# A change to a kernel

A Trainium2 kernel in raw Bass. Each change is traced through the code before it is run; then its result is given, and at the end why.

## The inputs

From the reference program:

~~~python
kernel_name = 'mk_gnn_preln_d2_gnn_r8_118a41'
~~~

The reference program's inputs, by name, type and shape:

~~~text
x: float32 [12500, 128]
src: int32 [200000]
dst: int32 [200000]
edge_attr_50: float32 [200000, 50]
L0_gnn_W_rel: float32 [128, 128]
L0_gnn_W_root: float32 [128, 128]
L0_gnn_b_rel: float32 [128]
L1_gnn_We1: float32 [50, 128]
L1_gnn_be1: float32 [128]
L1_gnn_We2: float32 [128, 128]
L1_gnn_be2: float32 [128]
L1_gnn_Wn1: float32 [128, 128]
L1_gnn_bn1: float32 [128]
L1_gnn_Wn2: float32 [128, 128]
L1_gnn_bn2: float32 [128]
~~~

## The kernel

This version passes the check below.

~~~python
from contextlib import ExitStack
import concourse.bass as bass
from concourse import mybir
F32 = mybir.dt.float32
I32 = mybir.dt.int32
ALU = mybir.AluOpType
ACT = mybir.ActivationFunctionType
AX = mybir.AxisListType
P = 128
N_NODES = 12500
N_EDGES = 200000
D = 128
D_EDGE = 50
EPS = 1e-5
TB = 4
BLOCK = TB * P
N_BLOCKS = -(-N_EDGES // BLOCK)
U = 17
ITERS = N_BLOCKS // U
assert ITERS * U == N_BLOCKS
GROUPS = -(-N_NODES // BLOCK)
N_PAD = GROUPS * BLOCK
BLOCKS_PAD = 512
BASE_MAX = N_PAD - P
HALF = 9
GB = 3
G = -(-U // GB)
N_SUMS = ITERS * G
assert G % 2 == 0 and HALF % GB == 0 and U == (G - 1) * GB + 2
H_SETS = 5
assert GROUPS % H_SETS == 0
H_BY_ACT = (3, 4)
LATE = GROUPS - (ITERS - 1)
LATE_STEPS = -(-GROUPS // LATE)
assert LATE > 0 and BASE_MAX > N_NODES and LATE * LATE_STEPS - GROUPS < LATE
def build(nc, x, src_cols, dst_cols, dst_blocks, ef_blocks, w_rel_t, w_root_t, b_rel, we1, be1, we2, be2,
          wn1, bn1, wn2, bn2, out):
    h_rows = nc.dram_tensor("h_rows", (N_PAD, D), F32, kind="Internal").ap()
    h1_rows = nc.dram_tensor("h1_rows", (N_PAD, D), F32, kind="Internal").ap()
    y_rows = nc.dram_tensor("y_rows", (N_PAD, D), F32, kind="Internal").ap()
    lo_dram = nc.dram_tensor("lo_dram", (P, BLOCKS_PAD // P), I32, kind="Internal").ap()
    hi_dram = nc.dram_tensor("hi_dram", (P, BLOCKS_PAD // P), I32, kind="Internal").ap()
    def node_group(rows, g):
        return rows.rearrange("(g t p) f -> g p t f", t=TB, p=P)[bass.ds(g, 1)].rearrange("g p t f -> p (g t) f")
    with ExitStack() as ctx:
        def sb(name, shape, dt=F32):
            return ctx.enter_context(nc.sbuf_tensor(name, shape, dt))
        def bank(name):
            return ctx.enter_context(nc.psum_tensor(name, [P, TB * P], F32))
        def sem(name):
            return ctx.enter_context(nc.semaphore(name))
        agg = [sb("agg0", [P, N_PAD]), sb("agg1", [P, N_PAD])]
        rows = sb("rows", [P, U, TB, D])
        onehot = sb("onehot", [P, 2, GB * TB, P])
        idx = sb("idx", [P, U * TB], I32)
        dst_sb = sb("dst_sb", [P, N_BLOCKS, TB], I32)
        dst_rel = sb("dst_rel", [P, N_BLOCKS + GB, TB])
        blk_sb = agg[1][:, 0:BLOCKS_PAD // P * BLOCK].bitcast(I32).rearrange("p (c e) -> p c e", e=BLOCK)
        lo_sb = sb("lo_sb", [P, BLOCKS_PAD // P], I32)
        hi_sb = sb("hi_sb", [P, BLOCKS_PAD // P], I32)
        base_all = sb("base_all", [P, BLOCKS_PAD], I32)
        hi_row = sb("hi_row", [1, BLOCKS_PAD], I32)
        sum_base = sb("sum_base", [P, N_SUMS], I32)
        sum_hi = sb("sum_hi", [1, N_SUMS], I32)
        base_row = sb("base_row", [1, N_SUMS], I32)
        diff_row = sb("diff_row", [1, N_SUMS], I32)
        due_row = sb("due_row", [1, N_SUMS], I32)
        span = sb("span", [1, 2], I32)
        plan = sb("plan", [1, 2], I32)
        iota_i = sb("iota_i", [P, P], I32)
        part_i = sb("part_i", [P, 1], I32)
        iota_f = sb("iota_f", [P, P])
        part_f = sb("part_f", [P, 1])
        ident = sb("ident", [P, P])
        eps = sb("eps", [P, 1])
        w_rel_sb, w_root_sb = sb("w_rel_sb", [D, D]), sb("w_root_sb", [D, D])
        we1_sb, we2_sb = sb("we1_sb", [D_EDGE, D]), sb("we2_sb", [D, D])
        wn1_sb, wn2_sb = sb("wn1_sb", [D, D]), sb("wn2_sb", [D, D])
        be1_col, be2_col, bn1_col = sb("be1_col", [D, 1]), sb("be2_col", [D, 1]), sb("bn1_col", [D, 1])
        b_rel_all, bn2_all = sb("b_rel_all", [P, D]), sb("bn2_all", [P, D])
        e_stats, e_mv = sb("e_stats", [P, U, TB, 6]), sb("e_mv", [P, U, TB, 2])
        e_std, e_rstd, e_shift = sb("e_std", [P, U, TB]), sb("e_rstd", [P, U, TB]), sb("e_shift", [P, U, TB])
        n_stats, n_mv = sb("n_stats", [P, LATE, TB, 6]), sb("n_mv", [P, LATE, TB, 2])
        n_std, n_rstd = sb("n_std", [P, LATE, TB]), sb("n_rstd", [P, LATE, TB])
        n_shift = sb("n_shift", [P, LATE, TB])
        xs, ys = sb("xs", [P, LATE, TB, D]), sb("ys", [P, LATE, TB, D])
        def node_sets(name, k):
            return [sb(name, [P, TB, D])[:, :, :]] + [rows[:, (LATE - 1) * k + r, :, :] for r in range(LATE - 1)]
        def flat(sets):
            return [s.rearrange("p t f -> p (t f)") for s in sets]
        node_work = sb("node_work", [P, 3, BLOCK])
        def work_sets(k):
            return [node_work[:, k, :].rearrange("p (t f) -> p t f", t=TB),
                    *(rows[:, (LATE - 1) * k + r, :, :] for r in range(LATE - 1))]
        hs, h1s = work_sets(0)[0], work_sets(1)
        hT, aggT = flat(node_sets("hT", 3)), flat(work_sets(2))
        ef = [sb("ef_a", [D_EDGE, GB, BLOCK])[:, :, :], node_work[0:D_EDGE, :, :]]
        hidden = sb("hidden", [P, 2, BLOCK])
        iota_ps = bank("iota_ps")
        seg_ps = bank("seg")
        hid_ps = [bank("hid_a"), bank("hid_b"), bank("hid_c")]
        ew_ps = [bank("ew_a"), bank("ew_b")]
        node = bank("node")
        seg = [[seg_ps, ew_ps[0]], [seg_ps, seg_ps]]
        node_t, node_o = [node, hid_ps[0], ew_ps[0]], [node, hid_ps[1], ew_ps[1]]
        weights = agg[0][:, 0:2 * BLOCK].rearrange("p (b e) -> p b e", e=BLOCK)
        h_table = agg[1]
        h_x = [xs[:, 0, :, :], xs[:, 1, :, :], xs[:, 2, :, :], hs, h1s[0]]
        h_out = [ys[:, 0, :, :], ys[:, 1, :, :], ys[:, 2, :, :],
                 *(s.rearrange("p (t f) -> p t f", t=TB) for s in (hT[0], aggT[0]))]
        h_turn = [*hid_ps, *ew_ps]
        assert LATE <= 3
        s_idx_a, s_idx_b = sem("s_idx_a"), sem("s_idx_b")
        s_dst, s_blk, s_lo_out, s_hi_out = sem("s_dst"), sem("s_blk"), sem("s_lo_out"), sem("s_hi_out")
        s_lohi, s_lohi_back = sem("s_lohi"), sem("s_lohi_back")
        s_wts = sem("s_wts")
        s_iota, s_const, s_setup, s_plan = sem("s_iota"), sem("s_const"), sem("s_setup"), sem("s_plan")
        s_ident, s_pass = sem("s_ident"), sem("s_pass")
        s_rows = [[sem(f"s_rows{l}_{g}") for g in range(G)] for l in range(2)]
        s_seg = [sem("s_seg_done0"), sem("s_seg_done1")]
        s_acc = [sem("s_acc_done0"), sem("s_acc_done1")]
        s_onehot = sem("s_onehot")
        s_bn, s_recip = sem("s_bn"), sem("s_recip")
        s_stats, s_std, s_shift, s_h = sem("s_stats"), sem("s_std"), sem("s_shift"), sem("s_h")
        s_ef = [sem("s_ef_a"), sem("s_ef_b")]
        s_hid, s_silu, s_ew, s_msg = sem("s_hid_done"), sem("s_silu"), sem("s_ew_done"), sem("s_msg")
        s_ew_t, s_weights = sem("s_ew_turned"), sem("s_weights")
        s_nx, s_nT, s_nbias = sem("s_nx"), sem("s_nT"), sem("s_nbias")
        s_nx1 = sem("s_nx1")
        s_nbn, s_nstats, s_nstd, s_nrecip = sem("s_nbn"), sem("s_nstats"), sem("s_nstd"), sem("s_nrecip")
        s_nshift = sem("s_nshift")
        s_no, s_nh1, s_ny, s_h1_out, s_y_out = sem("s_no"), sem("s_nh1"), sem("s_ny"), sem("s_h1_out"), sem("s_y_out")
        s_my, s_mhid, s_msilu, s_mo, s_mbias = sem("s_my"), sem("s_mhid"), sem("s_msilu"), sem("s_mo"), sem("s_mbias")
        s_mout, s_out = sem("s_mout"), sem("s_out")
        s_hx = [sem(f"s_hx{r}") for r in range(H_SETS)]
        s_hbn, s_hstats, s_hstd, s_hrecip = sem("s_hbn"), sem("s_hstats"), sem("s_hstd"), sem("s_hrecip")
        s_hshift, s_hh, s_hturn = sem("s_hshift"), sem("s_hh"), sem("s_hturn")
        s_hcopy = [sem(f"s_hcopy{r}") for r in range(H_SETS)]
        s_hstore = [sem(f"s_hstore{r}") for r in range(H_SETS)]
        block = ctx.enter_context(nc.Block())
        N_WTS = 11
        def blocks_of(g):
            return range(g * GB, min((g + 1) * GB, U))
        def landed(i, g):
            share = 16 * TB * len(blocks_of(g))
            return i * share + share
        def summed(i, g):
            return i * G + (G + g + 1)
        def hold(eng, s, value):
            eng.wait_ge(s, value)
            eng.nop(nofuse=True)
        def load_plan(eng):
            eng.wait_ge(s_plan, 1)
            passes = eng.value_load(plan[0:1, 0:1], min_val=1, max_val=-(-N_PAD // P) + 1)
            n_late = eng.value_load(plan[0:1, 1:2], min_val=1, max_val=LATE_STEPS)
            return passes, n_late
        def loop_group(it):
            return (it + (GROUPS - 1)) % GROUPS
        def late_groups(j):
            return [(j * LATE + (GROUPS - LATE + r)) % GROUPS for r in range(LATE)]
        def side_by_side(updates):
            for u in sorted(updates[0]):
                for steps in updates:
                    steps[u]()
        def updates(layer, passes, n_late):
            return passes * (ITERS - 1 + layer) + n_late * LATE
        @block.sync
        def _(sp):
            def load_idx(it, first, last, s):
                sp.dma_start(idx[:, first * TB:last * TB],
                             src_cols[:, bass.ds(it * (U * TB) + first * TB, (last - first) * TB)]).then_inc(s, 16)
            load_idx(0, 0, HALF, s_idx_a)
            load_idx(0, HALF, U, s_idx_b)
            sp.dma_start(blk_sb[:, :, :], dst_blocks.rearrange("p (c e) -> p c e", e=BLOCK)).then_inc(s_blk, 16)
            def load_h(k, r):
                sp.dma_start(h_x[r], node_group(x, k * H_SETS + r)).then_inc(s_hx[r], 16)
            def store_h(k, r):
                hold(sp, s_hh, k * H_SETS + (r + 1))
                sp.dma_start(node_group(h_rows, k * H_SETS + r), h_out[r]).then_inc(s_hstore[r], 16)
            for r in range(H_SETS):
                load_h(0, r)
            sp.dma_start(dst_sb[:, :, :], dst_cols.rearrange("p (k t) -> p k t", t=TB)).then_inc(s_dst, 16)
            for dst, w in ((w_rel_sb, w_rel_t), (w_root_sb, w_root_t), (we1_sb, we1), (we2_sb, we2),
                           (wn1_sb, wn1), (wn2_sb, wn2), (be1_col, be1), (be2_col, be2), (bn1_col, bn1)):
                sp.dma_start(dst[:, :], w).then_inc(s_wts, 16)
            for dst, b in ((b_rel_all, b_rel), (bn2_all, bn2)):
                sp.dma_start(dst[:, :], b.to_broadcast([P, D])).then_inc(s_wts, 16)
            sp.wait_ge(s_lohi, 2)
            sp.dma_start(lo_dram, lo_sb[:, :]).then_inc(s_lo_out, 16)
            sp.dma_start(hi_dram, hi_sb[:, :]).then_inc(s_hi_out, 16)
            lo_row = lo_dram.rearrange("p c -> (p c)").rearrange("(a k) -> a k", a=1)
            sp.wait_ge(s_lo_out, 16)
            sp.dma_start(base_all[:, :], lo_row.to_broadcast([P, BLOCKS_PAD])).then_inc(s_lohi_back, 16)
            sp.wait_ge(s_hi_out, 16)
            sp.dma_start(hi_row[:, :], hi_dram.rearrange("p c -> (p c)").rearrange("(a k) -> a k", a=1)
                         ).then_inc(s_lohi_back, 16)
            with sp.Fori(0, GROUPS // H_SETS - 1) as k:
                for r in range(H_SETS):
                    store_h(k, r)
                    load_h(k + 1, r)
            for r in range(H_SETS):
                store_h(GROUPS // H_SETS - 1, r)
            for r in range(H_SETS):
                hold(sp, s_hstore[r], 16 * (GROUPS // H_SETS + 1))
            hold(sp, s_hturn, GROUPS)
            passes, n_late = load_plan(sp)
            def node_x(groups, n):
                hold(sp, s_ny, n + 1)
                for r, g in enumerate(groups):
                    sp.dma_start(xs[:, r, :, :], node_group(x, g)).then_inc(s_nx, 16)
            def next_idx(layer, i, it):
                for g in range(HALF // GB):
                    hold(sp, s_rows[layer][g], landed(i, g))
                load_idx(it + 1, 0, HALF, s_idx_a)
                for g in range(HALF // GB, G):
                    hold(sp, s_rows[layer][g], landed(i, g))
                load_idx(it + 1, HALF, U, s_idx_b)
            with sp.Fori(0, passes) as p:
                next_idx(0, p * ITERS, 0)
                with sp.Fori(1, ITERS) as it:
                    node_x([loop_group(it)], p * (ITERS - 1) + it - 1)
                    next_idx(0, p * ITERS + it, it)
            with sp.Fori(0, n_late) as j:
                node_x(late_groups(j), passes * (ITERS - 1) + j * LATE)
            hold(sp, s_y_out, updates(0, passes, n_late) * 16)
            def node_y(groups, n):
                hold(sp, s_mout, n + 1)
                for r, g in enumerate(groups):
                    sp.dma_start(ys[:, r, :, :], node_group(y_rows, g)).then_inc(s_my, 16)
            with sp.Fori(0, passes) as p:
                with sp.Fori(0, ITERS) as it:
                    i = p * ITERS + it
                    node_y([loop_group(it)], i)
                    next_idx(1, i, it)
            with sp.Fori(0, n_late) as j:
                node_y(late_groups(j), passes * ITERS + j * LATE)
        @block.gpsimd
        def _(pool):
            nc.gpsimd.iota(iota_i[:, :], pattern=[[1, P]], base=0, channel_multiplier=0)
            nc.gpsimd.iota(part_i[:, :], pattern=[[0, 1]], base=0, channel_multiplier=1)
            nc.gpsimd.iota(due_row[:, :], pattern=[[BLOCK, ITERS], [0, G]], base=0,
                           channel_multiplier=0).then_inc(s_iota, 1)
            passes_so_far = pool.alloc_register("passes_so_far")
            pool.reg_mov(passes_so_far, 1)
            def gather(layer, table, i, loads):
                for g in range(G):
                    if g == 0:
                        hold(pool, s_idx_a, loads * 16 + 16)
                    if g == HALF // GB:
                        hold(pool, s_idx_b, loads * 16 + 16)
                    hold(pool, s_seg[layer], i * G + (g + 1))
                    for u in blocks_of(g):
                        for t in range(TB):
                            j = u * TB + t
                            pool.indirect_dma_start(
                                out=rows[:, u, t, :], out_offset=None, in_=table,
                                in_offset=bass.IndirectOffsetOnAxis(ap=idx[:, j:j + 1], axis=0),
                            ).then_inc(s_rows[layer][g], 16)
            with pool.Fori(0, passes_so_far) as p:
                gather(0, x, p * ITERS, p * ITERS)
                for r in range(H_SETS):
                    hold(pool, s_hstore[r], 16 * (GROUPS // H_SETS + 1))
                with pool.Fori(1, ITERS) as it:
                    i = p * ITERS + it
                    gather(0, h_rows, i, i)
                hold(pool, s_plan, 1)
                pool.reg_load(passes_so_far, plan[0:1, 0:1])
            passes, n_late = load_plan(pool)
            hold(pool, s_h1_out, updates(0, passes, n_late) * 16)
            hold(pool, s_ny, updates(0, passes, n_late) + 1)
            with pool.Fori(0, passes) as p:
                with pool.Fori(0, ITERS) as it:
                    i = p * ITERS + it
                    gather(1, h1_rows, i, passes * ITERS + i)
        @block.tensor
        def _(pe):
            pe.sem_inc(s_seg[0], G)
            pe.sem_inc(s_seg[1], G)
            pe.sem_inc(s_weights, 1)
            for r in range(H_SETS):
                pe.sem_inc(s_hstore[r], 16)
                pe.sem_inc(s_hcopy[r], 1)
            pe.wait_ge(s_ident, 1)
            with pe.Fori(0, GROUPS // H_SETS) as k:
                for r in range(H_SETS):
                    n = k * H_SETS + r
                    pe.wait_ge(s_hcopy[r], k + 1)
                    pe.wait_ge(s_hh, n + 1)
                    for t in range(TB):
                        tr = pe.transpose(h_turn[r][:, t * P:(t + 1) * P], h_out[r][:, t, :], ident[:, :])
                    tr.then_inc(s_hturn, 1)
            for r in range(H_SETS):
                hold(pe, s_hcopy[r], GROUPS // H_SETS + 1)
            passes, n_late = load_plan(pe)
            pe.wait_ge(s_wts, 16 * N_WTS)
            def segment_sum(layer, i, u):
                g, k = u // GB, u % GB
                if layer == 1 and k == 0:
                    pe.wait_ge(s_acc[1], i * G + (g + 1))
                last = u == blocks_of(g)[-1]
                for t in range(TB):
                    mm = pe.matmul(seg[layer][g % 2][:, 0:P], rows[:, u, t, :], onehot[:, g % 2, k * TB + t, :],
                                   start=(k == 0 and t == 0), stop=(last and t == TB - 1))
                if last:
                    mm.then_inc(s_seg[layer], 1)
            def node_update0(n, r):
                def product():
                    pe.wait_ge(s_nT, n + 1)
                    for t in range(TB):
                        o = node_o[r][:, t * D:(t + 1) * D]
                        pe.matmul(o, hT[r][:, t * P:(t + 1) * P], w_root_sb[:, :], start=True, stop=False)
                        mm = pe.matmul(o, aggT[r][:, t * P:(t + 1) * P], w_rel_sb[:, :], start=False, stop=True)
                    mm.then_inc(s_no, 1)
                return {1: product}
            with pe.Fori(0, passes) as p:
                for g in range(G):
                    pe.wait_ge(s_onehot, p * (N_SUMS + 1) + (g + 1))
                    for u in blocks_of(g):
                        pe.wait_ge(s_h, p * U + (u + 1))
                        segment_sum(0, p * ITERS, u)
                with pe.Fori(1, ITERS) as it:
                    i = p * ITERS + it
                    steps = node_update0(p * (ITERS - 1) + it - 1, 0)
                    for g in range(G):
                        if g in steps:
                            steps[g]()
                        pe.wait_ge(s_onehot, i * G + p + (g + 1))
                        pe.wait_ge(s_rows[0][g], landed(i, g))
                        for u in blocks_of(g):
                            segment_sum(0, i, u)
            hold(pe, s_acc[0], passes * N_SUMS + 1)
            with pe.Fori(0, n_late) as j:
                side_by_side([node_update0(passes * (ITERS - 1) + j * LATE + r, r) for r in range(LATE)])
            def edge_hidden(i, u, freed):
                g, k = u // GB, u % GB
                if freed is not None:
                    hold(pe, s_weights, freed + 1)
                if k == 0:
                    pe.wait_ge(s_ef[g % 2], i * (8 * G) + 16 * (g // 2 + 1))
                pe.matmul(hid_ps[u % 3][:, :], we1_sb[:, :], ef[g % 2][:, k, :], start=True, stop=True
                          ).then_inc(s_hid, 1)
            def edge_weights(i, u):
                pe.wait_ge(s_silu, i * U + (u + 1))
                pe.matmul(hid_ps[u % 3][:, :], we2_sb[:, :], hidden[:, u % 2, :], start=True, stop=True
                          ).then_inc(s_ew_t, 1)
            def edge_turned(i, u):
                pe.wait_ge(s_weights, i * U + (u + 2))
                for t in range(TB):
                    tr = pe.transpose(ew_ps[u % 2][:, t * P:(t + 1) * P], weights[:, u % 2, t * P:(t + 1) * P],
                                      ident[:, :])
                tr.then_inc(s_ew, 1)
            def node_update1(g, n, r, acc_done):
                def hidden_layer():
                    hold(pe, s_mout, n - r + 1)
                    hold(pe, s_acc[1], acc_done)
                    pe.matmul(node_t[r][:, :], wn1_sb[:, :], agg[1][:, bass.ds(g * BLOCK, BLOCK)],
                              start=True, stop=True).then_inc(s_mhid, 1)
                def product():
                    pe.wait_ge(s_msilu, n + 1)
                    for t in range(TB):
                        mm = pe.matmul(node_o[r][:, t * D:(t + 1) * D], hT[r][:, t * P:(t + 1) * P], wn2_sb[:, :],
                                       start=True, stop=True)
                    mm.then_inc(s_mo, 1)
                return {4: hidden_layer, 7: product}
            edge_hidden(0, 0, None)
            edge_hidden(0, 1, None)
            edge_weights(0, 0)
            with pe.Fori(0, passes) as p:
                with pe.Fori(0, ITERS) as it:
                    i = p * ITERS + it
                    steps = node_update1(loop_group(it), i, 0, i * G + 1)
                    def summed_block(u):
                        pe.wait_ge(s_msg, i * U + (u + 1))
                        segment_sum(1, i, u)
                    for u in range(U):
                        if u in steps:
                            steps[u]()
                        if u + 2 < U:
                            edge_hidden(i, u + 2, i * U + u)
                            edge_weights(i, u + 1)
                            edge_turned(i, u)
                        elif u + 1 < U:
                            edge_weights(i, u + 1)
                            edge_hidden(i + 1, 0, i * U + (u + 1))
                            edge_turned(i, u)
                        else:
                            edge_hidden(i + 1, 1, i * U + (u + 1))
                            edge_turned(i, u)
                            edge_weights(i + 1, 0)
                        if u > 0:
                            summed_block(u - 1)
                    summed_block(U - 1)
            hold(pe, s_weights, passes * ITERS * U + 2)
            hold(pe, s_silu, passes * ITERS * U + 2)
            with pe.Fori(0, n_late) as j:
                side_by_side([node_update1(g, passes * ITERS + j * LATE + r, r, passes * N_SUMS + 1)
                              for r, g in enumerate(late_groups(j))])
        @block.scalar
        def _(act):
            act.wait_ge(s_const, 1)
            with act.Fori(0, GROUPS // H_SETS) as k:
                def std_h(r):
                    act.wait_ge(s_hstats, k * H_SETS + (r + 1))
                    nc.scalar.activation(e_std[:, r, :], e_mv[:, r, :, 1], ACT.Sqrt,
                                         bias=eps[:, :]).then_inc(s_hstd, 1)
                def relu_h(r):
                    act.wait_ge(s_hshift, k * H_SETS + (r + 1))
                    act.wait_ge(s_hcopy[r], k + 1)
                    act.wait_ge(s_hstore[r], k * 16 + 16)
                    for t in range(TB):
                        op = nc.scalar.activation(h_out[r][:, t, :], h_x[r][:, t, :], ACT.Relu,
                                                  bias=e_shift[:, r, t:t + 1], scale=e_rstd[:, r, t:t + 1])
                    op.then_inc(s_hh, 1)
                std_h(0)
                for r in range(H_SETS):
                    if r + 1 < H_SETS:
                        std_h(r + 1)
                    relu_h(r)
                for r in H_BY_ACT:
                    act.wait_ge(s_hturn, k * H_SETS + (r + 1))
                    nc.scalar.activation(h_table[:, bass.ds(k * (H_SETS * BLOCK) + r * BLOCK, BLOCK)],
                                         h_turn[r][:, :], ACT.Copy).then_inc(s_hcopy[r], 1)
            passes, n_late = load_plan(act)
            act.wait_ge(s_wts, 16 * N_WTS)
            for r in range(H_SETS):
                hold(act, s_hcopy[r], GROUPS // H_SETS + 1)
            for r in range(H_SETS):
                hold(act, s_hstore[r], 16 * (GROUPS // H_SETS + 1))
            def edge_std(n, u):
                act.wait_ge(s_stats, n + (u + 1))
                nc.scalar.activation(e_std[:, u, :], e_mv[:, u, :, 1], ACT.Sqrt, bias=eps[:, :]).then_inc(s_std, 1)
            def edge_relu(n, u):
                act.wait_ge(s_shift, n + (u + 1))
                for t in range(TB):
                    op = nc.scalar.activation(rows[:, u, t, :], rows[:, u, t, :], ACT.Relu,
                                              bias=e_shift[:, u, t:t + 1], scale=e_rstd[:, u, t:t + 1])
                op.then_inc(s_h, 1)
            def node_std(n, r):
                act.wait_ge(s_nstats, n + 1)
                nc.scalar.activation(n_std[:, r, :], n_mv[:, r, :, 1], ACT.Sqrt, bias=eps[:, :]).then_inc(s_nstd, 1)
            def node_relu(dst, n, r):
                act.wait_ge(s_nshift, n + 1)
                for t in range(TB):
                    op = nc.scalar.activation(dst[:, t, :], xs[:, r, t, :], ACT.Relu,
                                              bias=n_shift[:, r, t:t + 1], scale=n_rstd[:, r, t:t + 1])
                op.then_inc(s_nh1, 1)
            def node_update0(g, n, r, acc_done, issued):
                def turned():
                    nc.scalar.activation(hT[r], h_table[:, bass.ds(g * BLOCK, BLOCK)], ACT.Copy)
                    act.wait_ge(s_acc[0], acc_done)
                    nc.scalar.activation(aggT[r], agg[0][:, bass.ds(g * BLOCK, BLOCK)],
                                         ACT.Copy).then_inc(s_nT, 1)
                def h1():
                    node_relu(h1s[r], n, r)
                    act.wait_ge(s_nh1, n + 1)
                    act.dma_start(node_group(h1_rows, g), h1s[r]).then_inc(s_h1_out, 16)
                def y():
                    act.wait_ge(s_ny, n + 2)
                    act.dma_start(node_group(y_rows, g), ys[:, r, :, :]).then_inc(s_y_out, 16)
                def stored():
                    act.wait_ge(s_h1_out, issued * 16)
                    act.wait_ge(s_y_out, issued * 16)
                return {0: turned, 1: lambda: node_std(n, r), 2: h1, 3: y, 4: stored}
            with act.Fori(0, passes) as p:
                edge_std(p * U, 0)
                for u in range(U):
                    edge_relu(p * U, u)
                    if u + 1 < U:
                        edge_std(p * U, u + 1)
                with act.Fori(1, ITERS) as it:
                    n = p * (ITERS - 1) + it - 1
                    side_by_side([node_update0(loop_group(it), n, 0, (p * ITERS + it) * G + 1, n + 1)])
            hold(act, s_acc[0], passes * N_SUMS + 1)
            with act.Fori(0, n_late) as j:
                n = passes * (ITERS - 1) + j * LATE
                side_by_side([node_update0(g, n + r, r, passes * N_SUMS + 1, n + LATE)
                              for r, g in enumerate(late_groups(j))])
            def node_update1(g, n, r, issued):
                def hidden_layer():
                    act.wait_ge(s_mhid, n + 1)
                    nc.scalar.activation(hT[r], node_t[r][:, :], ACT.Silu, bias=bn1_col[:, :]).then_inc(s_msilu, 1)
                def result():
                    act.wait_ge(s_mout, n + 2)
                    act.dma_start(node_group(out, g), xs[:, r, :, :]).then_inc(s_out, 16)
                def stored():
                    act.wait_ge(s_out, issued * 16)
                return {5: hidden_layer, 11: result, 15: stored}
            def load_ef(it, g):
                first, blocks = g * GB, len(blocks_of(g))
                act.dma_start(ef[g % 2][:, 0:blocks, :],
                              ef_blocks[bass.ds(it * U + first, blocks)].rearrange("k c e -> c k e")
                              ).then_inc(s_ef[g % 2], 16)
            def edge_silu(i, u):
                act.wait_ge(s_hid, i * U + (u + 1))
                nc.scalar.activation(hidden[:, u % 2, :], hid_ps[u % 3][:, :], ACT.Silu,
                                     bias=be1_col[:, :]).then_inc(s_silu, 1)
            def edge_weights(i, u):
                act.wait_ge(s_ew_t, i * U + (u + 1))
                nc.scalar.activation(weights[:, u % 2, :], hid_ps[u % 3][:, :], ACT.Identity,
                                     bias=be2_col[:, :]).then_inc(s_weights, 1)
            load_ef(0, 0)
            load_ef(0, 1)
            edge_silu(0, 0)
            with act.Fori(0, passes) as p:
                with act.Fori(0, ITERS) as it:
                    i = p * ITERS + it
                    steps = node_update1(loop_group(it), i, 0, i + 1)
                    for u in range(U):
                        g = u // GB
                        if u == blocks_of(g)[-1]:
                            load_ef(it + (g + 2) // G, (g + 2) % G)
                        if u + 1 < U:
                            edge_silu(i, u + 1)
                        else:
                            edge_silu(i + 1, 0)
                        edge_weights(i, u)
                        if u in steps:
                            steps[u]()
            edge_silu(passes * ITERS, 1)
            edge_weights(passes * ITERS, 0)
            hold(act, s_ew, passes * ITERS * U)
            for b in range(2):
                hold(act, s_ef[b], passes * (8 * G * ITERS) + 16)
            with act.Fori(0, n_late) as j:
                n = passes * ITERS + j * LATE
                side_by_side([node_update1(g, n + r, r, n + LATE) for r, g in enumerate(late_groups(j))])
        @block.vector
        def _(dve):
            v = nc.vector
            dve.sem_inc(s_acc[0], 1)
            dve.sem_inc(s_acc[1], 1)
            dve.sem_inc(s_ny, 1)
            dve.sem_inc(s_mout, 1)
            v.memset(eps[:, :], EPS).then_inc(s_const, 1)
            dve.wait_ge(s_iota, 1)
            v.tensor_copy(iota_ps[:, 0:P], iota_i[:, :])
            v.tensor_copy(iota_f[:, :], iota_i[:, :])
            v.tensor_copy(part_f[:, :], part_i[:, :]).then_inc(s_setup, 1)
            dve.wait_ge(s_setup, 1)
            v.tensor_scalar(ident[:, :], iota_f[:, :], part_f[:, 0:1], None, ALU.is_equal).then_inc(s_ident, 1)
            dve.wait_ge(s_blk, 16)
            v.tensor_reduce(lo_sb[:, :], blk_sb[:, :, :], AX.X, ALU.min).then_inc(s_lohi, 1)
            v.tensor_reduce(hi_sb[:, :], blk_sb[:, :, :], AX.X, ALU.max).then_inc(s_lohi, 1)
            def stats_of(src, u, s_part, part, s_all):
                for t in range(TB):
                    op = v.bn_stats(e_stats[:, u, t, :], src[:, t, :])
                op.then_inc(s_part, 1)
                hold(dve, s_part, part)
                for t in range(TB):
                    op = v.bn_aggr(e_mv[:, u, t, :], e_stats[:, u, t, :])
                op.then_inc(s_all, 1)
            def shift_of(u, s_root, s_inverse, s_done, count):
                dve.wait_ge(s_root, count)
                v.reciprocal(e_rstd[:, u, :], e_std[:, u, :]).then_inc(s_inverse, 1)
                dve.wait_ge(s_inverse, count)
                v.scalar_tensor_tensor(e_shift[:, u, :], e_mv[:, u, :, 0], -1.0, e_rstd[:, u, :],
                                       ALU.mult, ALU.mult).then_inc(s_done, 1)
            with dve.Fori(0, GROUPS // H_SETS) as k:
                def stats_h(r):
                    dve.wait_ge(s_hx[r], k * 16 + 16)
                    stats_of(h_x[r], r, s_hbn, k * H_SETS + (r + 1), s_hstats)
                def copy_h(r):
                    dve.wait_ge(s_hturn, k * H_SETS + (r + 1))
                    v.tensor_copy(h_table[:, bass.ds(k * (H_SETS * BLOCK) + r * BLOCK, BLOCK)],
                                  h_turn[r][:, :]).then_inc(s_hcopy[r], 1)
                stats_h(0)
                for r in range(H_SETS):
                    if r + 1 < H_SETS:
                        stats_h(r + 1)
                    shift_of(r, s_hstd, s_hrecip, s_hshift, k * H_SETS + (r + 1))
                    if r >= 2:
                        copy_h(r - 2)
            v.memset(agg[0][:, :], 0.0)
            dve.wait_ge(s_lohi_back, 32)
            def reduce_sums(dst, per_block, op):
                by_iter = per_block[:, 0:N_BLOCKS].rearrange("p (i u) -> p i u", u=U)
                out = dst[:, :].rearrange("p (i g) -> p i g", g=G)
                full = (G - 1) * GB
                v.tensor_reduce(out[:, :, 0:G - 1], by_iter[:, :, 0:full].rearrange("p i (g k) -> p i g k", k=GB),
                                AX.X, op)
                return v.tensor_reduce(out[:, :, G - 1], by_iter[:, :, full:U], AX.X, op)
            reduce_sums(sum_base, base_all, ALU.min).then_inc(s_setup, 1)
            reduce_sums(sum_hi, hi_row, ALU.max).then_inc(s_setup, 1)
            dve.wait_ge(s_setup, 3)
            v.tensor_copy(base_row[:, :], sum_base[0:1, :])
            v.tensor_tensor(diff_row[:, :], sum_hi[:, :], sum_base[0:1, :], ALU.subtract).then_inc(s_setup, 1)
            dve.wait_ge(s_setup, 4)
            v.tensor_reduce(span[:, 0:1], diff_row[:, :], AX.X, ALU.max).then_inc(s_setup, 1)
            dve.wait_ge(s_setup, 5)
            v.tensor_tensor(diff_row[:, :], sum_base[0:1, :], due_row[:, :], ALU.subtract).then_inc(s_setup, 1)
            v.tensor_scalar(plan[:, 0:1], span[:, 0:1], 7, None, ALU.arith_shift_right).then_inc(s_setup, 1)
            dve.wait_ge(s_setup, 7)
            v.tensor_reduce(span[:, 1:2], diff_row[:, :], AX.X, ALU.min).then_inc(s_setup, 1)
            dve.wait_ge(s_setup, 8)
            v.tensor_scalar(plan[:, 0:1], plan[:, 0:1], 1.0, None, ALU.add).then_inc(s_setup, 1)
            v.tensor_scalar(span[:, 1:2], span[:, 1:2], 0.0, 1.0 - LATE_STEPS, ALU.is_ge, ALU.mult).then_inc(s_setup, 1)
            dve.wait_ge(s_setup, 10)
            v.tensor_scalar(plan[:, 1:2], span[:, 1:2], float(LATE_STEPS), None, ALU.add).then_inc(s_plan, 1)
            passes, n_late = load_plan(dve)
            dve.wait_ge(s_dst, 16)
            def window_targets():
                full = (G - 1) * GB * TB
                dst = dst_sb[:, :, :].rearrange("p (i u) t -> p i (u t)", u=U)
                rel = dst_rel[:, 0:N_BLOCKS, :].rearrange("p (i u) t -> p i (u t)", u=U)
                base = sum_base[:, :].rearrange("p (i g) -> p i g", g=G)
                v.tensor_tensor(rel[:, :, 0:full].rearrange("p i (g e) -> p i g e", g=G - 1),
                                dst[:, :, 0:full].rearrange("p i (g e) -> p i g e", g=G - 1),
                                base[:, :, 0:G - 1].unsqueeze(3).to_broadcast([P, ITERS, G - 1, GB * TB]),
                                ALU.subtract)
                return v.tensor_tensor(rel[:, :, full:U * TB], dst[:, :, full:U * TB],
                                       base[:, :, G - 1:G].to_broadcast([P, ITERS, U * TB - full]), ALU.subtract)
            def next_pass(n):
                v.tensor_scalar(dst_rel[:, :, :], dst_rel[:, :, :], float(P), None, ALU.subtract)
                v.tensor_scalar(base_row[:, :], base_row[:, :], float(P), float(BASE_MAX), ALU.add,
                                ALU.min).then_inc(s_pass, 1)
                dve.wait_ge(s_pass, n)
            def one_hot(it, g):
                tiles = len(blocks_of(g)) * TB
                return v.tensor_tensor(
                    onehot[:, g % 2, 0:tiles, :],
                    iota_ps[:, 0:P].unsqueeze(1).to_broadcast([P, tiles, P]),
                    dst_rel[:, bass.ds(it * U + g * GB, tiles // TB), :].rearrange("p k t -> p (k t)").unsqueeze(2)
                    .to_broadcast([P, tiles, P]),
                    ALU.is_equal)
            def add_window(layer, i, it, g):
                base = dve.value_load(base_row[0:1, bass.ds(it * G + g, 1)], min_val=0, max_val=BASE_MAX)
                window = agg[layer][:, bass.ds(base, P)]
                dve.wait_ge(s_acc[layer], i * G + (g + 1))
                dve.wait_ge(s_seg[layer], summed(i, g))
                v.tensor_tensor(window, seg[layer][g % 2][:, 0:P], window, ALU.add).then_inc(s_acc[layer], 1)
            def edge_stats(p, u):
                if u % GB == 0:
                    dve.wait_ge(s_rows[0][u // GB], landed(p * ITERS, u // GB))
                stats_of(rows[:, u, :, :], u, s_bn, p * U + (u + 1), s_stats)
            def edge_shift(p, u):
                shift_of(u, s_std, s_recip, s_shift, p * U + (u + 1))
            def node_stats(n, r):
                for t in range(TB):
                    op = v.bn_stats(n_stats[:, r, t, :], xs[:, r, t, :])
                op.then_inc(s_nbn, 1)
                hold(dve, s_nbn, n + 1)
                for t in range(TB):
                    op = v.bn_aggr(n_mv[:, r, t, :], n_stats[:, r, t, :])
                op.then_inc(s_nstats, 1)
            def node_shift(n, r):
                dve.wait_ge(s_nstd, n + 1)
                v.reciprocal(n_rstd[:, r, :], n_std[:, r, :]).then_inc(s_nrecip, 1)
                dve.wait_ge(s_nrecip, n + 1)
                v.scalar_tensor_tensor(n_shift[:, r, :], n_mv[:, r, :, 0], -1.0, n_rstd[:, r, :],
                                       ALU.mult, ALU.mult).then_inc(s_nshift, 1)
            def node_update0(n, r, loaded):
                def x1():
                    dve.wait_ge(s_no, n + 1)
                    o = node_o[r][:, :].rearrange("p (t f) -> p t f", t=TB)
                    v.tensor_tensor(o, o, b_rel_all[:, :].unsqueeze(1).to_broadcast([P, TB, D]),
                                    ALU.add).then_inc(s_nbias, 1)
                    dve.wait_ge(s_nbias, n + 1)
                    dve.wait_ge(s_nx, loaded * 16)
                    v.tensor_tensor(xs[:, r, :, :], o, xs[:, r, :, :], ALU.add).then_inc(s_nx1, 1)
                    dve.wait_ge(s_nx1, n + 1)
                    node_stats(n, r)
                def y():
                    dve.wait_ge(s_nh1, n + 1)
                    v.tensor_tensor(ys[:, r, :, :], xs[:, r, :, :], h1s[r], ALU.add).then_inc(s_ny, 1)
                return {3: x1, 4: lambda: node_shift(n, r), 5: y}
            v.memset(dst_rel[:, N_BLOCKS:N_BLOCKS + GB, :], 0.0)
            window_targets().then_inc(s_setup, 1)
            dve.wait_ge(s_setup, 11)
            hold(dve, s_hh, GROUPS)
            for r in range(H_SETS):
                hold(dve, s_hcopy[r], GROUPS // H_SETS + 1)
            with dve.Fori(0, passes) as p:
                one_hot(0, 0).then_inc(s_onehot, 1)
                edge_stats(p, 0)
                edge_stats(p, 1)
                edge_shift(p, 0)
                for u in range(U):
                    g = u // GB
                    if u + 2 < U:
                        edge_stats(p, u + 2)
                    if u + 1 < U:
                        edge_shift(p, u + 1)
                    if u == blocks_of(g)[-1]:
                        if g > 0:
                            add_window(0, p * ITERS, 0, g - 1)
                        one_hot((g + 1) // G, (g + 1) % G).then_inc(s_onehot, 1)
                with dve.Fori(1, ITERS) as it:
                    i = p * ITERS + it
                    n = p * (ITERS - 1) + it - 1
                    steps = node_update0(n, 0, n + 1)
                    for g in range(G):
                        if g > 0:
                            add_window(0, i, it, g - 1)
                        else:
                            add_window(0, i - 1, it - 1, G - 1)
                        one_hot(it + (g + 1) // G, (g + 1) % G).then_inc(s_onehot, 1)
                        if g in steps:
                            steps[g]()
                add_window(0, p * ITERS + (ITERS - 1), ITERS - 1, G - 1)
                dve.wait_ge(s_acc[0], p * N_SUMS + (N_SUMS + 1))
                next_pass(p + 1)
            with dve.Fori(0, n_late) as j:
                n = passes * (ITERS - 1) + j * LATE
                side_by_side([node_update0(n + r, r, n + LATE) for r in range(LATE)])
            hold(dve, s_nT, updates(0, passes, n_late))
            v.memset(agg[1][:, :], 0.0)
            window_targets()
            v.tensor_copy(base_row[:, :], sum_base[0:1, :]).then_inc(s_setup, 1)
            dve.wait_ge(s_setup, 12)
            def message(i, u):
                dve.wait_ge(s_ew, i * U + (u + 1))
                if u % GB == 0:
                    dve.wait_ge(s_rows[1][u // GB], landed(i, u // GB))
                ew = ew_ps[u % 2][:, :].rearrange("p (t f) -> p t f", t=TB)
                v.tensor_tensor(rows[:, u, :, :], ew, rows[:, u, :, :], ALU.mult).then_inc(s_msg, 1)
            def node_update1(n, r, loaded):
                def result():
                    dve.wait_ge(s_mo, n + 1)
                    o = node_o[r][:, :].rearrange("p (t f) -> p t f", t=TB)
                    v.tensor_tensor(o, o, bn2_all[:, :].unsqueeze(1).to_broadcast([P, TB, D]),
                                    ALU.add).then_inc(s_mbias, 1)
                    dve.wait_ge(s_mbias, n + 1)
                    dve.wait_ge(s_my, loaded * 16)
                    v.tensor_tensor(xs[:, r, :, :], o, ys[:, r, :, :], ALU.add).then_inc(s_mout, 1)
                return {10: result}
            def edge_blocks(i, it, first):
                steps = node_update1(i, 0, i + 1)
                for u in range(U):
                    g, k = u // GB, u % GB
                    message(i, u)
                    if k == 0:
                        if g > 0:
                            add_window(1, i, it, g - 1)
                        elif not first:
                            add_window(1, i - 1, it - 1, G - 1)
                    if k == 1:
                        one_hot(it + (g + 1) // G, (g + 1) % G)
                    if u in steps:
                        steps[u]()
            with dve.Fori(0, passes) as p:
                one_hot(0, 0)
                edge_blocks(p * ITERS, 0, True)
                with dve.Fori(1, ITERS) as it:
                    edge_blocks(p * ITERS + it, it, False)
                add_window(1, p * ITERS + (ITERS - 1), ITERS - 1, G - 1)
                dve.wait_ge(s_acc[1], p * N_SUMS + (N_SUMS + 1))
                next_pass(passes + p + 1)
            with dve.Fori(0, n_late) as j:
                n = passes * ITERS + j * LATE
                side_by_side([node_update1(n + r, r, n + LATE) for r in range(LATE)])
def kernel(x, src, dst, edge_attr_50, L0_gnn_W_rel, L0_gnn_W_root, L0_gnn_b_rel, L1_gnn_We1, L1_gnn_be1,
           L1_gnn_We2, L1_gnn_be2, L1_gnn_Wn1, L1_gnn_bn1, L1_gnn_Wn2, L1_gnn_bn2):
    import numpy as np
    import concourse.bacc as bacc
    from concourse.bass_utils import run_bass_kernel_spmd as run
    edges_pad = N_BLOCKS * BLOCK
    x_pad = np.zeros((N_PAD, D), np.float32)
    x_pad[:N_NODES] = x
    src_pad = np.zeros(edges_pad, np.int32)
    src_pad[:N_EDGES] = src
    dst_pad = np.full(BLOCKS_PAD * BLOCK, N_NODES, np.int32)
    dst_pad[:N_EDGES] = dst
    ef_pad = np.zeros((edges_pad, D_EDGE), np.float32)
    ef_pad[:N_EDGES] = edge_attr_50
    src_cols = src_pad.reshape(-1, P).T
    ef_cols = ef_pad.reshape(N_BLOCKS, BLOCK, D_EDGE).transpose(0, 2, 1)
    arrays = {
        "x": x_pad,
        "src_cols": np.concatenate([src_cols, src_cols[:, :U * TB]], axis=1),
        "dst_cols": dst_pad[:edges_pad].reshape(-1, P).T,
        "dst_blocks": dst_pad.reshape(P, -1),
        "ef_blocks": np.concatenate([ef_cols, ef_cols[:2 * GB]]),
        "w_rel_t": np.asarray(L0_gnn_W_rel).T, "w_root_t": np.asarray(L0_gnn_W_root).T,
        "b_rel": np.asarray(L0_gnn_b_rel)[None, :],
        "we1": L1_gnn_We1, "be1": np.asarray(L1_gnn_be1)[:, None],
        "we2": L1_gnn_We2, "be2": np.asarray(L1_gnn_be2)[:, None],
        "wn1": L1_gnn_Wn1, "bn1": np.asarray(L1_gnn_bn1)[:, None],
        "wn2": L1_gnn_Wn2, "bn2": np.asarray(L1_gnn_bn2)[None, :],
    }
    arrays = {name: np.ascontiguousarray(a) for name, a in arrays.items()}
    nc = bacc.Bacc("TRN2", target_bir_lowering=False, num_devices=1)
    args = [nc.dram_tensor(name, a.shape, mybir.dt.from_np(a.dtype), kind="ExternalInput").ap()
            for name, a in arrays.items()]
    out = nc.dram_tensor("out", (N_PAD, D), F32, kind="ExternalOutput").ap()
    build(nc, *args, out)
    got = run(nc, [arrays], core_ids=[0])
    return got.results[0]["out"][:N_NODES]
~~~

## The check

Each version is built for the chip and then run in the instruction-level simulator with its race detector on. The run must end, and the outputs must be finite and agree with the reference within bounds. A version can fail by a data race, a semaphore race, a deadlock, NaN or inf, wrong values, a read of memory that it has not written, or a refusal by the build. The simulator fills memory that was never written with NaN and refuses most reads of bytes that still belong to an earlier tile. The race detector takes semaphore waits and drains, with what follows from them, as order. Queue order serves between TensorE's matmuls and transposes, except in the row-tile case below; on another engine it does not order a compute instruction's write after an earlier compute instruction's read, whatever the distance. It also counts as data races, when nothing orders them, two engines on one PSUM bank and 32-partition quadrant, reads included; two matmuls from different row tiles of one tiling mode into one bank and quadrant; and two Pool instructions in which different Q7 cores both read or both write the same 16 partitions, the cores being counted from each operand's start partition. A wait on an engine's compute instruction covers its earlier compute instructions. Most reads of SBUF or PSUM bytes last written under another tensor's name are refused, padding included.

## Change 1, to the kernel above

~~~diff
--- before.py
+++ after.py
@@ -116,7 +116,7 @@
         s_wts = sem("s_wts")
         s_iota, s_const, s_setup, s_plan = sem("s_iota"), sem("s_const"), sem("s_setup"), sem("s_plan")
         s_ident, s_pass = sem("s_ident"), sem("s_pass")
-        s_rows = [[sem(f"s_rows{l}_{g}") for g in range(G)] for l in range(2)]
+        s_rows = [[sem(f"s_rows{l}_{u}") for u in range(U)] for l in range(2)]
         s_seg = [sem("s_seg_done0"), sem("s_seg_done1")]
         s_acc = [sem("s_acc_done0"), sem("s_acc_done1")]
         s_onehot = sem("s_onehot")
@@ -141,9 +141,8 @@
         N_WTS = 11
         def blocks_of(g):
             return range(g * GB, min((g + 1) * GB, U))
-        def landed(i, g):
-            share = 16 * TB * len(blocks_of(g))
-            return i * share + share
+        def landed(i):
+            return i * (16 * TB) + 16 * TB
         def summed(i, g):
             return i * G + (G + g + 1)
         def hold(eng, s, value):
@@ -209,11 +208,11 @@
                 for r, g in enumerate(groups):
                     sp.dma_start(xs[:, r, :, :], node_group(x, g)).then_inc(s_nx, 16)
             def next_idx(layer, i, it):
-                for g in range(HALF // GB):
-                    hold(sp, s_rows[layer][g], landed(i, g))
+                for u in range(HALF):
+                    hold(sp, s_rows[layer][u], landed(i))
                 load_idx(it + 1, 0, HALF, s_idx_a)
-                for g in range(HALF // GB, G):
-                    hold(sp, s_rows[layer][g], landed(i, g))
+                for u in range(HALF, U):
+                    hold(sp, s_rows[layer][u], landed(i))
                 load_idx(it + 1, HALF, U, s_idx_b)
             with sp.Fori(0, passes) as p:
                 next_idx(0, p * ITERS, 0)
@@ -252,10 +251,13 @@
                     for u in blocks_of(g):
                         for t in range(TB):
                             j = u * TB + t
+                            if u > 0 and t == 1:
+                                hold(pool, s_rows[layer][u - 1], landed(i))
                             pool.indirect_dma_start(
                                 out=rows[:, u, t, :], out_offset=None, in_=table,
                                 in_offset=bass.IndirectOffsetOnAxis(ap=idx[:, j:j + 1], axis=0),
-                            ).then_inc(s_rows[layer][g], 16)
+                            ).then_inc(s_rows[layer][u], 16)
+                hold(pool, s_rows[layer][U - 1], landed(i))
             with pool.Fori(0, passes_so_far) as p:
                 gather(0, x, p * ITERS, p * ITERS)
                 for r in range(H_SETS):
@@ -325,8 +327,8 @@
                         if g in steps:
                             steps[g]()
                         pe.wait_ge(s_onehot, i * G + p + (g + 1))
-                        pe.wait_ge(s_rows[0][g], landed(i, g))
                         for u in blocks_of(g):
+                            pe.wait_ge(s_rows[0][u], landed(i))
                             segment_sum(0, i, u)
             hold(pe, s_acc[0], passes * N_SUMS + 1)
             with pe.Fori(0, n_late) as j:
@@ -629,8 +631,7 @@
                 dve.wait_ge(s_seg[layer], summed(i, g))
                 v.tensor_tensor(window, seg[layer][g % 2][:, 0:P], window, ALU.add).then_inc(s_acc[layer], 1)
             def edge_stats(p, u):
-                if u % GB == 0:
-                    dve.wait_ge(s_rows[0][u // GB], landed(p * ITERS, u // GB))
+                dve.wait_ge(s_rows[0][u], landed(p * ITERS))
                 stats_of(rows[:, u, :, :], u, s_bn, p * U + (u + 1), s_stats)
             def edge_shift(p, u):
                 shift_of(u, s_std, s_recip, s_shift, p * U + (u + 1))
@@ -709,8 +710,7 @@
             dve.wait_ge(s_setup, 12)
             def message(i, u):
                 dve.wait_ge(s_ew, i * U + (u + 1))
-                if u % GB == 0:
-                    dve.wait_ge(s_rows[1][u // GB], landed(i, u // GB))
+                dve.wait_ge(s_rows[1][u], landed(i))
                 ew = ew_ps[u % 2][:, :].rearrange("p (t f) -> p t f", t=TB)
                 v.tensor_tensor(rows[:, u, :, :], ew, rows[:, u, :, :], ALU.mult).then_inc(s_msg, 1)
             def node_update1(n, r, loaded):
~~~

### Trace

1. The hunks, in order.
 - Semaphores: `s_rows` goes from `[2][G]` to `[2][U]`, so from 2x6 to 2x17.
 - `landed`: loses its `g` argument and becomes `i * 64 + 64`.
 - `next_idx` (SP): holds on 9 blocks, loads `s_idx_a`, then holds on 8 blocks and loads `s_idx_b`.
 - `gather` (Pool): a new hold on block `u - 1` at `t == 1`, increments now on `s_rows[layer][u]`, and a new closing hold on block `U - 1`.
 - PE layer 0: the wait moves into the `u` loop.
 - DVE `edge_stats`: waits for every `u`.
 - DVE `message`: waits for every `u`.
 No buffer, bank or operand shape changes.

2. Constants. `N_BLOCKS` = ceil(200000/512) = 391, U = 17, ITERS = 23, GB = 3, G = 6. Groups 0..4 hold three blocks and group 5 holds two (15, 16). GROUPS = 25 and LATE = 3.

3. Do the semaphores still fit? The kernel's list comes to 2 (idx) + 4 + 2 + 1 + 4 + 2 = 15, then 34 for `s_rows` gives 49. `s_seg`, `s_acc`, `s_onehot`, `s_bn`, `s_recip` bring 56. Stats, std, shift, h give 60, `s_ef` 62, hid through weights 68. The `s_n*` names, with `s_h1_out` and `s_y_out`, bring 82. The layer 1 node names bring 89. `s_hx` 94, the seven `s_h*` singles 101, `s_hcopy` 106, `s_hstore` 111. The Trainium skill, in its overview, gives 256 hardware semaphores per NeuronCore, of which some are reserved, so 22 more leave room.

4. Counts. `gather` issues four DMAs per block, each `.then_inc(s_rows[layer][u], 16)`, so 64 per iteration on each block's semaphore. Trip i = 0 ends at 64, and `landed(0)` = 64. At i = 11 the value goes from 704 to 768, and `landed(11)` = 768. At i = 22 it ends at 1472, and `landed(22)` = 1472. A short group no longer matters: blocks 15 and 16 get the same 64 each. The values are smaller than the former 192 per trip.

5. Can a wait pass on a mixture of increments? The DMA page warns that two DMAs in flight on one semaphore make intermediate values meaningless. Every wait here asks for the full sum of all four DMAs of trip i. Could trip i+1 add to that semaphore while a trip i DMA is outstanding? Trip i+1 must first pass `hold(pool, s_idx_a, ...)` or `s_idx_b`. SP issues those loads only after its own holds on every block of that half. Pool's own new holds also cover each block of trip i, the last by the closing `hold(pool, s_rows[layer][U - 1], landed(i))`. The full value is therefore reached only by trip i's own increments.

6. Are all waiters past their wait before the next round's increments?
 - SP: blocks 0..8 are waited for before `load_idx(it + 1, 0, HALF, s_idx_a)`, and Pool's groups 0..2 are exactly blocks 0..8. Blocks 9..16 are likewise before `s_idx_b`, which Pool takes at g = 3.
 - PE: before group g of trip i+1, Pool holds `s_seg[layer]` at `(i+1)*G + g+1`. With the initial G this is the end of PE's group g in trip i. In trips `it >= 1` PE has by then executed `pe.wait_ge(s_rows[0][u], landed(i))` for each block of the group.
 - DVE in layer 0, it = 0: PE waits `s_h` at `p*U + u+1`. That comes from the ACT relu, which waits `s_shift`, which comes from DVE after `edge_stats(p, u)`. Each block's wait is therefore ordered before `s_seg`.
 - DVE in layer 1: PE's `summed_block` waits `s_msg` at `i*U + u+1`, which `message` increments after its wait on `s_rows[1][u]`.
 No unordered increment remains.

7. Does every reader of `rows` see landed data? In the old code one wait served three blocks. Now `edge_stats` waits on `s_rows[0][u]` for blocks 0, 1, 2 and so on without a condition, and ACT follows it through `s_stats` and `s_shift`. PE at `it >= 1` reads `rows[:, u, t, :]` directly after the wait for that same `u`. `message(i, u)` waits for that same `u` before reading and writing `rows[:, u, :, :]`. In layer 1 PE reads only after `s_msg`. No reader is left on the old group index, and no call still passes `g` to `landed`.

8. Is the index buffer overwritten too early? `idx[:, 0:36]` is read by the gathers of blocks 0..8. SP reloads it only after holds at `landed(i)` on all nine, and a full count means the data has landed. `idx[:, 36:68]` is guarded by blocks 9..16. Both writes follow the reads.

9. Can Pool's new holds hang? At u = 1, t = 0 is issued, then Pool holds `s_rows[layer][0]` at `landed(i)`. All four DMAs of block 0 have been issued earlier and depend on no engine afterwards. At u = 3, Pool first passes `s_idx` (if due) and `s_seg`, issues t = 0, then holds block 2, whose four DMAs went out at the end of group 0. At u = 16 it holds block 15, and the closing line holds block 16. At u = 0 the guard `u > 0` skips. Every target is met by DMAs already queued, so these holds add delay but no edge back to Pool.

10. Does the delay close a cycle elsewhere? Pool's remaining waits are the old ones. In layer 1, DVE `message(i, 0)` precedes `add_window(1, i-1, it-1, 5)`. It needs block 0 of trip i, which needs `s_seg` for group 0 of trip i-1 and `s_idx_a`. `s_idx_a` needs blocks 0..8 of trip i-1 landed and, in SP order, `node_y` of trip i-1, whose `s_mout` count n+1 is reached by the result before it. DVE now asks for a subset of what it asked before (one block, not three), so it waits for less. In layer 0, `edge_stats(p, u + 2)` running ahead of `add_window` needs only gathers whose `s_seg` values belong to the previous pass. DVE has already drained that pass with `s_acc[0]`. No cycle forms.

11. Is the first-pass loop with `passes_so_far` harmed? Gather 0 ends with its closing hold, then `s_hstore`, then trips 1..22, then `s_plan`. The plan comes from DVE's setup, which needs `s_lohi_back` and the h phase, and neither needs Pool. In that phase DVE does not read `rows`. The holds complete independently.

12. Reuse of `rows` in the late phases: `hT`, `aggT` and `h1s` alias blocks 0..7. Their writers wait on the final `s_acc[0]` or on the late layer 1 conditions, and every sum has read its rows by then. Layer 1's gather still waits on `s_h1_out` and `s_ny`. These lines are unchanged, and the new waits sit earlier or inside.

13. PE waits between matmuls of one accumulation in `seg[0][g % 2]`. `start` is only at `k == 0 and t == 0`, and `node_update0`'s product runs before the group, in bank `node`. Nothing else from PE lands in the seg bank between blocks 3g and 3g+2, so the bits survive a pause. DVE's reads of that bank still wait on `s_seg`. The last matmul's increment is unchanged.

14. Weighing. Every count matches (64 per block per trip), every consumer was moved to the block index, and the new Pool holds wait only on DMAs already issued. The riskiest new access is PE or DVE reading block u while blocks u+1 and later still land. It closes with the wait on `s_rows[layer][u]` at `landed(i)` before each read, directly or, for PE at it = 0 of layer 0 and in layer 1, through `s_h` and `s_msg`. The forecast is that the version passes. The residual risk lies in how the builder handles the added waits.

Verdict before the run: it passes the check (chance of passing: 93 in 100).

### Result

The version passed the check. It also gave the right result on a Trainium2 chip.

## Why change 1 passed

A near version failed with a semaphore race:

~~~text
SemaphoreRace: Pool (I-506) waits for semaphore $115 s_rows0_0 >= 48, which can be met by Pool (I-491) (incremented it to 16), Pool (I-494) (incremented it to 32), Pool (I-497) (incremented it to 48) and also by Pool (I-494) (incremented it to 32), Pool (I-497) (incremented it to 48), Pool (I-500) (incremented it to 64): on hardware the wait may pass after either.
~~~

From that version to this one (the hunks that bear on the fault; 4 others are left out):

~~~diff
--- before.py
+++ after.py
@@ -117,5 +117,5 @@
         s_iota, s_const, s_setup, s_plan = sem("s_iota"), sem("s_const"), sem("s_setup"), sem("s_plan")
         s_ident, s_pass = sem("s_ident"), sem("s_pass")
-        s_rows = [[sem(f"s_rows{l}_{g}") for g in range(G)] for l in range(2)]
+        s_rows = [[sem(f"s_rows{l}_{u}") for u in range(U)] for l in range(2)]
         s_seg = [sem("s_seg_done0"), sem("s_seg_done1")]
         s_acc = [sem("s_acc_done0"), sem("s_acc_done1")]
@@ -142,10 +142,6 @@
         def blocks_of(g):
             return range(g * GB, min((g + 1) * GB, U))
-        def landed(i, g):
-            share = 16 * TB * len(blocks_of(g))
-            return i * share + share
-        def all_but_one_landed(i, u):
-            g = u // GB
-            return i * (16 * TB * len(blocks_of(g))) + 16 * (TB * (u - g * GB + 1) - 1)
+        def landed(i):
+            return i * (16 * TB) + 16 * TB
         def summed(i, g):
             return i * G + (G + g + 1)
@@ -256,9 +252,11 @@
                         for t in range(TB):
                             j = u * TB + t
+                            if u > 0 and t == 1:
+                                hold(pool, s_rows[layer][u - 1], landed(i))
                             pool.indirect_dma_start(
                                 out=rows[:, u, t, :], out_offset=None, in_=table,
                                 in_offset=bass.IndirectOffsetOnAxis(ap=idx[:, j:j + 1], axis=0),
-                            ).then_inc(s_rows[layer][g], 16)
-                        hold(pool, s_rows[layer][g], all_but_one_landed(i, u))
+                            ).then_inc(s_rows[layer][u], 16)
+                hold(pool, s_rows[layer][U - 1], landed(i))
             with pool.Fori(0, passes_so_far) as p:
                 gather(0, x, p * ITERS, p * ITERS)
~~~

The weak place is Pool's own throttle in `gather`, which stops Pool between gathers while a DMA is still in flight. The near version ran `hold(pool, s_rows[layer][g], all_but_one_landed(i, u))` after four DMAs on one semaphore. For block 0 of trip 0 that asks for 16 * (4 - 1) = 48. The message shows 48 met either by I-491, I-494, I-497 or by I-494, I-497, I-500. The race is that the value does not say which DMA is missing. The DMA page gives the reason: nothing orders DMAs across the 16 engines, and two in flight on one semaphore can fill each other's count.

This version also leaves one DMA in flight, but that DMA belongs to the next block and increments another semaphore. After `t == 0` of block u, Pool runs `hold(pool, s_rows[layer][u - 1], landed(i))`. `landed(i)` is `i * (16 * TB) + 16 * TB`, so trip 0 asks for 64, all four DMAs of block u - 1. Only that one set of increments can reach 64. The next increments of that semaphore come a trip later, behind this hold. `hold(pool, s_rows[layer][U - 1], landed(i))` closes block 16 the same way. Every target is met by DMAs already issued, so the holds cannot hang.

The trace in hindsight. Step 5 decided it: each wait asks for the full sum of four DMAs, and the next trip cannot add before it. Steps 4 and 9 support it with 64 per block per trip and targets already issued.

Step 11 is false in "neither needs Pool": the Vector setup runs `dve.wait_ge(s_iota, 1)`, which Pool's third `iota` increments, and `s_ident` for the h phase follows from it. Pool issues those before any gather, so no cycle forms.

Step 12 is false in "alias blocks 0..7": `h1s` takes blocks 2 and 3, `aggT` 4 and 5, `hT` 6 and 7, so the aliases are blocks 2 to 7.

Step 14's residual doubt about the builder was a guess; the result settles it.

To carry over. When a wait is added on a semaphore that several DMAs increment, check that its value is the full sum of everything issued on it so far, or that each increment left out is ordered after those it counts; to leave one DMA in flight without that order, put that DMA on another semaphore.
